# A change to a kernel

A Trainium2 kernel in raw Bass. Each change is traced through the code before it is run; then its result is given, and at the end why.

## The inputs

From the reference program:

~~~python
kernel_name = 'mk_xattn_seq_d2_seqx_r8_70f1e6'
~~~

The reference program's inputs, by name, type and shape:

~~~text
x: float32 [32, 64, 256]
ctx_2048: float32 [32, 64, 256]
mask_BxS2_ik0: int32 [32, 64]
L0_xattn_q_w: float32 [256, 256]
L0_xattn_q_b: float32 [256]
L0_xattn_kv_w: float32 [256, 512]
L0_xattn_kv_b: float32 [512]
L0_xattn_out_w: float32 [256, 256]
L0_xattn_out_b: float32 [256]
L0_xattn_postnorm_w: float32 [256]
L0_xattn_mlp_w1: float32 [256, 1024]
L0_xattn_mlp_b1: float32 [1024]
L0_xattn_mlp_w2: float32 [1024, 256]
L0_xattn_mlp_b2: float32 [256]
L1_xattn_gamma: float32 [64]
L1_xattn_beta: float32 [64]
L1_xattn_Wq: float32 [512, 64]
L1_xattn_bq: float32 [512]
L1_xattn_Wkv: float32 [1024, 64]
L1_xattn_bkv: float32 [1024]
L1_xattn_Wo: float32 [64, 512]
L1_xattn_bo: float32 [64]
~~~

## The kernel

This version passes the check below. Parts that the changes do not touch are left out, as marked.

~~~python
from contextlib import ExitStack
import concourse.bass as bass
from concourse import mybir
F32 = mybir.dt.float32
F32R = mybir.dt.float32r
BF16 = mybir.dt.bfloat16
I32 = mybir.dt.int32
ALU = mybir.AluOpType
ACT = mybir.ActivationFunctionType
AX = mybir.AxisListType
NB = 32
GB = 4
NG = NB // GB
# ... lines 14 to 19 stand in the diff
SMW = 823
class Engine:
    def __init__(self, sem):
        self.sem = sem
        self.n = 0
        self.todo = []
        self.seen = {}
    def do(self, emit, *after, inc=True):
        waits = []
        for t in after:
            if t is None:
                continue
            sem, v = t
            if self.seen.get(id(sem), 0) < v:
                self.seen[id(sem)] = v
                waits.append((sem, v))
        if inc:
            self.n += 1
        self.todo.append((waits, emit, self.sem if inc else None, 1))
        return (self.sem, self.n)
    def dma(self, emit, sem, count, *after):
        self.do(emit, *after, inc=False)
        waits, emit, _, _ = self.todo[-1]
        self.todo[-1] = (waits, emit, sem, 16)
        return (sem, 16 * count)
    def play(self, eng):
        for waits, emit, sem, k in self.todo:
            for s, v in waits:
                eng.wait_ge(s, v)
            if emit is None:
                continue
            ins = emit(eng)
            if sem is not None:
                ins.then_inc(sem, k)
def build(nc, hT, xn_d, ctx_d, msk_d, qw_d, kvw_d, ow_d, w1_d, w2_d, l1_d, sm_d, out_d):
    with ExitStack() as es:
        def sb(name, shape, dt=F32):
            return es.enter_context(nc.sbuf_tensor(name, shape, dt))
        def sem(name):
            return es.enter_context(nc.semaphore(name))
        bank = [es.enter_context(nc.psum_tensor(f"bank{i}", [128, 512], F32)) for i in range(8)]
        PE, VE, SC, PO, SY = (Engine(sem(n)) for n in ("s_pe", "s_ve", "s_sc", "s_po", "s_sy"))
        small = sb("small", [128, SMW])
        def sm(name):
            a, n = SM[name]
            return small[:, a:a + n]
# ... lines 66 to 70 left out
        w2 = [sb(f"w2{i}", [128, 8, 256], F32R) for i in range(2)]
        MM = [sb(f"MM{i}", [128, 512], F32R) for i in range(2)]
        WS = sb("WS", [128, 512], F32R)
        uu = sb("uu", [128, 8])
        cbias = sb("cbias", [128, 1])
        obt = sb("obt", [128, 256])
        mski = sb("mski", [1, GB, 64], I32)
        mrow = [sb(f"mrow{i}", [128, GB, 128], BF16) for i in range(2)]
        onesb = sb("onesb", [128, 128], BF16)
        hraw = sb("hraw", [128, 2, GB, 128])
        hh = [sb(f"hh{i}", [128, 2, GB, 128], F32R) for i in range(2)]
        xnat = sb("xnat", [128, 2, 256])
        xo = sb("xo", [128, 2, 256])
        kT = sb("kT", [128, 2, GB, 128])
        qT = sb("qT", [128, 2, GB, 64])
        vv = sb("vv", [128, GB, 256])
        QDb = sb("QDb", [128, 2, 2, 8, 64])
        QD = [QDb[:, i] for i in range(2)]
        E0 = [sb(f"E0{i}", [128, 8, 128]) for i in range(2)]
        PT0 = sb("PT0", [128, 8, 128])
        nm0 = [sb(f"nm0{i}", [128, 8]) for i in range(2)]
        sum0 = [sb(f"sum0{i}", [128, 8]) for i in range(2)]
        rs0 = [sb(f"rs0{i}", [128, 8]) for i in range(2)]
        tmpo = [sb(f"tmpo{i}", [128, 2, 64]) for i in range(2)]
        AO = sb("AO", [128, 2, GB, 64])
        aos = [sb(f"aos{i}", [128, 2, GB, 64], F32R) for i in range(2)]
# ... lines 97 to 101 left out
        hm = sb("hm", [128, 8, 256])
        gs = [sb(f"gs{i}", [128, 4, 256], F32R) for i in range(2)]
        X1 = [sb(f"X1{i}", [128, 256]) for i in range(4)]
        craw = sb("craw", [128, GB, 256])
        CH = [sb(f"CH{i}", [128, GB, 256], F32R) for i in range(2)]
        CL = [sb(f"CL{i}", [128, GB, 256], F32R) for i in range(2)]
# ... lines 108 to 115 left out
        bb = sb("bb", [128, 1])
        xnb = sb("xnb", [128, 2, 256])
        xnrm = [xnb[:, i] for i in range(2)]
        XS = [sb(f"XS{i}", [128, 256], F32R) for i in range(2)]
        QS = [sb(f"QS{i}", [128, 8, 256], F32R) for i in range(2)]
        VW = [sb(f"VW{i}", [128, 2, 512]) for i in range(2)]
        E1b = sb("E1b", [128, 4, 2, 256])
        E1 = [E1b[:, i] for i in range(4)]
        nm1 = [sb(f"nm1{i}", [128, 2]) for i in range(4)]
        sum1 = [sb(f"sum1{i}", [128, 2]) for i in range(4)]
        rs1 = [sb(f"rs1{i}", [128, 2]) for i in range(4)]
        PT1b = sb("PT1b", [128, 3, 2, 256])
        PT1 = [PT1b[:, i] for i in range(3)]
        sto = xnb[:, :, :]
        stk, stq = PT1b[:, 0:2], PT1b[:, 2]
        stw1 = hm[:, :, :].rearrange("p k n -> p (k n)").rearrange("p (k n) -> p k n", k=2)
# ... lines 132 to 152 stand in the diff
        def three(out, a, b, start, stop, *after, inc=False):
            mm(out, a[0], b[0], start, False, *after)
            mm(out, a[0], b[1], False, False)
            return mm(out, a[1], b[0], False, stop, inc=inc)
        def f(ap):
            return ap.bitcast(F32)
        d_sm, d_q, d_kv, d_o, d_w1, d_w2, d_l1, d_mk = (sem(n) for n in
                                                        ("d_sm", "d_q", "d_kv", "d_o", "d_w1", "d_w2", "d_l1", "d_mk"))
        d_h, d_x, d_c, d_out = sem("d_h"), sem("d_x"), sem("d_c"), [sem("d_out0"), sem("d_out1")]
        t_small = SY.dma(lambda e: e.dma_start(small[:, :], sm_d), d_sm, 1)
        free_hraw, free_x, free_craw = (), (), ()
        loads = {}
        def load_group(g, after_h=(), after_x=(), after_c=()):
            th = SY.dma(lambda e: e.dma_start(hraw[:, :, :, :], hT[g].rearrange("p (k b t) -> p k b t", k=2, b=GB)),
                        d_h, g + 1, *after_h)
            tx = SY.dma(lambda e: e.dma_start(xnat[:, :, :], xn_d[g].rearrange("(u p) s -> p u s", p=128)),
                        d_x, g + 1, *after_x)
            src = ctx_d[g * GB:(g + 1) * GB].rearrange("b c s -> c b s")
            SY.dma(lambda e: e.dma_start(craw[0:64, :, :], src), d_c, 2 * g + 1, *after_c)
            tc = SY.dma(lambda e: e.dma_start(craw[64:128, :, :], src), d_c, 2 * g + 2)
            tk_ = SY.dma(lambda e: e.dma_start(mski[:, :, :], msk_d[:, g * GB:(g + 1) * GB, :]), d_mk, g + 1)
            loads[g] = (th, tx, tc, tk_)
# ... lines 175 to 177 left out
        t_qw = SY.dma(lambda e: e.dma_start(stq[:, :, :], qw_d.rearrange("(k p) n -> p k n", p=128)), d_q, 1)
        t_ow = SY.dma(lambda e: e.dma_start(sto[:, :, :], ow_d.rearrange("(k p) n -> p k n", p=128)), d_o, 1)
        t_w1 = SY.dma(lambda e: e.dma_start(stw1[:, :, :], w1_d.rearrange("(k p) n -> p k n", p=128)), d_w1, 1)
        t_w2 = SY.dma(lambda e: e.dma_start(stage[:, :, :], w2_d.rearrange("(k p) n -> p k n", p=128)), d_w2, 1)
        t_l1 = SY.dma(lambda e: e.dma_start(l1w[:, :, :], l1_d.rearrange("w o n -> o w n")), d_l1, 1)
        def split(hi, lo, src, *after):
            t = VE.do(lambda e: e.tensor_copy(hi, src), *after)
            return VE.do(lambda e: e.tensor_tensor(lo, src, f(hi), ALU.subtract), t)
        t_ones = PO.do(lambda e: e.memset(onesb[:, :], 1.0))
        PO.do(lambda e: e.memset(mrow[0][:, :, :], 0.0))
        t_mz = PO.do(lambda e: e.memset(mrow[1][:, :, :], 0.0))
        t_hh0 = split(hh[0][:, :, :, :], hh[1][:, :, :, :], hraw[:, :, :, :], loads[0][0])
        t_wk = split(wk[0][:, :, :], wk[1][:, :, :], stk[:, 0, :, :], t_kvw)
        t_wv = split(wv[0][:, :, :], wv[1][:, :, :], stk[:, 1, :, :], t_kvw)
        t_wq = split(wq[0][:, :, :], wq[1][:, :, :], stq[:, :, :], t_qw)
# ... lines 193 to 204 stand in the diff
                        t_w1, t_small) for k in range(2)]
            ready["w1"] = split(w1[0][:, :, :], w1[1][:, :, :], stw1[:, :, :], *ts)
            ready["w2"] = split(w2[0][:, :, :], w2[1][:, :, :], stage[:, :, :], t_w2)
            yield
            W = l1w[:, :, :].rearrange("o w (h c) -> o w h c", h=8)
            def both(b, col, n, lhsT, rhs, start, stop, *after, inc=False):
# ... lines 211 to 224 stand in the diff
            for h in range(8):
                tU = both(bU, 8, 1, W[:, 3, h, :], bv[0:64, h:h + 1], False, h == 7, inc=h == 7)
# ... lines 227 to 243 stand in the diff
        def layer0(g):
            th, tx, tc, tkm = loads[g]
            t_mrow = VE.do(lambda e: e.tensor_scalar(mrow[g % 2][0:1, :, 0:64], mski[:, :, :], 0.0, NEG, ALU.is_equal,
                                                     ALU.mult), tkm, t_mz, qd_free[(GB - 1) % 2])
            if g == 0:
                thh = st["hh"]
# ... lines 250 to 293 stand in the diff
                [128, 2, 256]), ALU.add), tx, ready["obt"], *st["xo_free"])
            t_xb = PO.do(lambda e: e.tensor_tensor(xnat[:, :, :], xnat[:, :, :], sm("b2").unsqueeze(1).to_broadcast(
# ... lines 296 to 396 stand in the diff
                    ysq[:, :], yy[:, u, :], yy[:, u, :], 1.0 / 256, 0.0, ALU.mult, ALU.add, ss[:, u:u + 1]), t)
                t = tt
            t = VE.do(lambda e: e.tensor_scalar(rr[:, :], ss[:, :], 1e-6, None, ALU.add), t)
            t = PO.do(lambda e: e.tensor_tensor(rr[:, :], rr[:, :], sm("mh"), ALU.pow), t)
            yield
            for u in range(2):
# ... lines 403 to 456 stand in the diff
                                                         ALU.subtract), t1, *c_free[cs])
            yield
            if g + 1 < NG:
                load_group(g + 1, (thh,), (x1_ready[2 * g + 1],), (c_ready[g], t_mrow))
            yield
        xn_ready, qs_ready, vw_ready = {}, {}, {}
        xnrm_free, xs_free, qs_free, vw_free = [(), ()], [(), ()], [(), ()], [(), ()]
        def norm_pair(p):
# ... lines 465 to 481 stand in the diff
            t = VE.do(lambda e: e.tensor_tensor(mb[:, :], mu[:, :], aa[:, :], ALU.mult), t)
            t = VE.do(lambda e: e.tensor_tensor(bb[:, :], sm("beta"), mb[:, :], ALU.subtract), t)
            xn_ready[p] = VE.do(lambda e: e.tensor_scalar(xnrm[p % 2][:, :], x[:, :], aa[:, 0:1], bb[:, 0:1],
                                                          ALU.mult, ALU.add), t, *xnrm_free[p % 2])
            yield
        def prep(n):
            p, o, s, g, bg = n // 2, 64 * (n % 2), n % 2, n // GB, n % GB
            if n % 2 == 0:
# ... lines 490 to 542 stand in the diff
                t = mm(pb[:, i * 256:(i + 1) * 256], a, CL[g % 2][:, bg, :], False, True, inc=i == 1)
            if h == 7:
# ... lines 545 to 557 stand in the diff
            t = VE.do(lambda e: e.reciprocal(rs1[r][:, :], sum1[r][:, :]), hs["e", t_])
# ... lines 559 to 578 stand in the diff
            r3, s, c = t_ % 3, n % 2, 64 * (h % 2)
            o = OB[c:c + 64, s * 256:(s + 1) * 256]
            for j in range(2):
                t = mm(o, VW[s][:, j, h * 64:(h + 1) * 64], PT1[r3][:, j, :], h < 2 and j == 0, h >= 6 and j == 1,
                       hs["t", t_], vw_ready[n][j], o_free[0], inc=j == 1)
            pt1_free[r3] = t
            if h == 7:
                vw_free[s] = (t,)
                hs["v", n] = t
        def finish(n):
            p, a, s = n // 2, 64 * (n % 2), n % 2
            x = X1[p % 4]
            o = OB[:, s * 256:(s + 1) * 256]
            t = VE.do(lambda e: e.scalar_tensor_tensor(y1[p % 2][a:a + 64, :], o[a:a + 64, :], cbias[a:a + 64, 0:1],
                                                       x[a:a + 64, :], ALU.add, ALU.add), hs["v", n], yo_free[p % 2],
                      ready["u"])
            z = 64 - a
            t = VE.do(lambda e: e.tensor_tensor(y1[p % 2][a:a + 64, :], o[z:z + 64, :], y1[p % 2][a:a + 64, :],
                                                ALU.add), t, None)
            o_free[0] = t
            if s == 1:
# ... lines 600 to 643 stand in the diff
        def _(e):
            SY.play(e)
        @block.tensor
        def _(e):
            PE.play(e)
        @block.vector
        def _(e):
            VE.play(e)
        @block.scalar
        def _(e):
            SC.play(e)
        @block.gpsimd
        def _(e):
            PO.play(e)
def kernel(x, ctx_2048, mask_BxS2_ik0, L0_xattn_q_w, L0_xattn_q_b, L0_xattn_kv_w, L0_xattn_kv_b, L0_xattn_out_w,
# ... lines 659 to 667 left out
    h = np.concatenate([ctx, x], axis=1).reshape(NG, GB, 128, 2, 128)
    hT = asc(h.transpose(0, 4, 3, 1, 2)).reshape(NG, 128, 2 * GB * 128)
# ... lines 670 to 674 left out
    l1 = asc(np.stack([heads(L1_xattn_Wq), heads(wkv[0]), heads(wkv[1]), heads(np.asarray(L1_xattn_Wo).T)]))
# ... lines 676 to 679 left out
    put("qb", np.asarray(L0_xattn_q_b).reshape(2, 128).T)
    put("kb", kvb[:, 0].reshape(2, 128).T)
    put("vb", kvb[:, 1].reshape(2, 128).T)
    put("b1", np.asarray(L0_xattn_mlp_b1).reshape(8, 128).T)
    put("pw", np.asarray(L0_xattn_postnorm_w).reshape(2, 128).T)
# ... lines 685 to 690 left out
    put("bq", twice(np.asarray(L1_xattn_bq).reshape(8, 64).T))
    bkv = np.asarray(L1_xattn_bkv).reshape(2, 8, 64)
    put("bk", twice(bkv[0].T))
    put("bv", twice(bkv[1].T))
    p = np.arange(128)
    put("par", ((p[:, None] // 16) % 2 == np.arange(2)[None, :]).astype(np.float32))
    put("hm", (p[:, None] // 16 == np.arange(8)[None, :]).astype(np.float32))
# ... lines 698 to 701 left out
    put("avg", np.where(p[:, None] // 64 == p[None, :] // 64, np.float32(1 / 64), np.float32(0)))
    arrays = {
        "hT": hT, "xn": asc(x.reshape(NG, 256, 256)), "ctx": asc(ctx),
        "msk": asc(np.asarray(mask_BxS2_ik0)).reshape(1, NB, 64), "qw": asc(L0_xattn_q_w), "kvw": kvw,
        "ow": asc(L0_xattn_out_w), "w1": asc(L0_xattn_mlp_w1), "w2": asc(L0_xattn_mlp_w2), "l1": l1, "sm": small,
# ... lines 707 to 710 left out
    out = nc.dram_tensor("out_0", (NB, 64, 256), F32, kind="ExternalOutput").ap()
# ... lines 712 to 714 left out
~~~

## The check

Each version is built for the chip and then run in the instruction-level simulator with its race detector on. The run must end, and the outputs must be finite and agree with the reference within bounds. A version can fail by a data race, a semaphore race, a deadlock, NaN or inf, wrong values, a read of memory that it has not written, or a refusal by the build. The simulator fills memory that was never written with NaN and refuses most reads of bytes that still belong to an earlier tile. The race detector takes semaphore waits and drains, with what follows from them, as order. Queue order serves between TensorE's matmuls and transposes, except in the row-tile case below; on another engine it does not order a compute instruction's write after an earlier compute instruction's read, whatever the distance. It also counts as data races, when nothing orders them, two engines on one PSUM bank and 32-partition quadrant, reads included; two matmuls from different row tiles of one tiling mode into one bank and quadrant; and two Pool instructions in which different Q7 cores both read or both write the same 16 partitions, the cores being counted from each operand's start partition. A wait on an engine's compute instruction covers its earlier compute instructions. Most reads of SBUF or PSUM bytes last written under another tensor's name are refused, padding included.

## Change 1, to the kernel above

~~~diff
--- before.py
+++ after.py
@@ -14,6 +14,8 @@
 NH0 = 16
 NH1 = 8
 NEG = -1.0e30
+CFG = (105, 26, 2, 3, 4, 5, 6)
+PH = 1
 SM = dict(qb=(0, 2), kb=(2, 2), vb=(4, 2), b1=(6, 8), pw=(14, 2), gamma=(16, 1), beta=(17, 1),
           bo=(18, 1), bq=(19, 8), bk=(27, 8), bv=(35, 8), par=(43, 2), hm=(45, 8), ob=(53, 256), b2=(309, 256),
           ident=(565, 128), avg=(693, 128), mh=(821, 2))
@@ -132,21 +134,16 @@
         stage = QDb[:, :, :, :, :].rearrange("p a b c d -> p (a b c d)").rearrange("p (k n) -> p k n", k=8)
         l1w = E1b[0:64, :, :, :].rearrange("p w a n -> p w (a n)")
         y1 = [sb(f"y1{i}", [128, 256]) for i in range(2)]
-        class Ring:
+        class Banks:
             def __init__(self, banks):
-                self.banks = banks
-                self.free = [() for _ in banks]
-                self.i = 0
+                self.idle = [(b, ()) for b in banks]
             def take(self):
-                for _ in self.banks:
-                    k = self.i % len(self.banks)
-                    self.i += 1
-                    if self.free[k] is not None:
-                        break
-                fr, self.free[k] = self.free[k], None
-                return k, self.banks[k], fr
-        RS, RT, RG = Ring([bank[0], bank[1]]), Ring([bank[2], bank[3]]), Ring([bank[5], bank[6], bank[7]])
-        OB = bank[4]
+                b, after = self.idle.pop(0)
+                return b, after
+            def give(self, b, *after):
+                self.idle.append((b, after))
+        BK = Banks(bank[0:7])
+        OB = bank[7]
         def mm(out, lhsT, rhs, start, stop, *after, inc=False):
             return PE.do(lambda e: e.matmul(out, lhsT, rhs, start=start, stop=stop, skip_group_check=True), *after,
                          inc=inc)
@@ -193,12 +190,12 @@
         ready = {}
         def weights_late():
             ready["wo"] = split(wo[0][:, :, :], wo[1][:, :, :], sto[:, :, :], t_ow)
-            k, b, fr = RG.take()
+            b, fr = BK.take()
             vb = sm("vb")
             mm(b[:, 0:256], vb[:, 0:1].to_broadcast([128, 128]), sto[:, 0, :], True, False, t_ow, t_small, *fr)
             t = mm(b[:, 0:256], vb[:, 1:2].to_broadcast([128, 128]), sto[:, 1, :], False, True, inc=True)
             ready["obt"] = VE.do(lambda e: e.tensor_tensor(obt[:, :], b[:, 0:256], sm("ob"), ALU.add), t)
-            RG.free[k] = (ready["obt"],)
+            BK.give(b, ready["obt"])
             yield
             pw = sm("pw")
             ts = [VE.do(lambda e, k=k: e.tensor_scalar(stw1[:, k, :], stw1[:, k, :], pw[:, k:k + 1], None, ALU.mult),
@@ -211,14 +208,14 @@
                 for a in range(0, 128, 64):
                     t = mm(b[a:a + 64, col:col + n], lhsT, rhs, start, stop, *after, inc=inc and a == 64)
                 return t
-            k1, bM, f1 = RG.take()
+            bM, f1 = BK.take()
             for h in range(8):
                 tM = both(bM, h * 64, 64, W[:, 0, h, :], W[:, 1, h, :], h == 0, h == 7,
                         t_l1, *f1, inc=h == 7)
-            k2, bV, f2 = RG.take()
+            bV, f2 = BK.take()
             for h in range(8):
                 tV = both(bV, h * 64, 64, W[:, 2, h, :], W[:, 3, h, :], h == 0, h == 7, *f2, inc=h == 7)
-            k3, bU, f3 = RG.take()
+            bU, f3 = BK.take()
             bq, bv = sm("bq"), sm("bv")
             for h in range(8):
                 both(bU, h, 1, W[:, 1, h, :], bq[0:64, h:h + 1], h == 0, h == 7, t_small, *f3)
@@ -227,17 +224,18 @@
             t = VE.do(lambda e: e.tensor_scalar(MM[0][:, :], bM[:, :], 0.125, None, ALU.mult), tM)
             ready["M"] = VE.do(lambda e: e.scalar_tensor_tensor(MM[1][:, :], bM[:, :], 0.125, f(MM[0][:, :]),
                                                                 ALU.mult, ALU.subtract), t)
-            RG.free[k1] = (ready["M"],)
+            BK.give(bM, ready["M"])
             t1 = VE.do(lambda e: e.tensor_copy(WS[:, :], bV[:, :]), tV)
             ready["V"] = VE.do(lambda e: e.tensor_tensor(WS[64:128, :], bV[64:128, :], f(WS[64:128, :]),
                                                          ALU.subtract), t1)
-            RG.free[k2] = (ready["V"],)
+            BK.give(bV, ready["V"])
             VE.do(lambda e: e.tensor_scalar(uu[:, :], bU[:, 0:8], 0.125, None, ALU.mult), tU)
             ready["u"] = VE.do(lambda e: e.tensor_tensor(cbias[:, :], bU[:, 8:9], sm("bo"), ALU.add))
-            RG.free[k3] = (ready["u"],)
+            BK.give(bU, ready["u"])
             yield
         st = dict(hh=t_hh0, hh_free=(), kT_free=(), qT_free=(), vv_free=(), ao_free=(), aos_free=(), xo_free=(),
-                  yn_free=(), ynT_free=(), gs_free=(), hm_free=(), gl_free=())
+                  yn_free=(), ynT_free=(), hm_free=(), gl_free=())
+        st["gs_free", 0] = st["gs_free", 1] = None
         qd_free, e0_free, pt0_free = [None, None], [None, None], [None, None]
         x1_ready, x1_free = {}, [(), (), (), ()]
         c_ready, c_free = {}, [(), ()]
@@ -250,44 +248,50 @@
             else:
                 thh = split(hh[0][:, :, :, :], hh[1][:, :, :, :], hraw[:, :, :, :], th, *st["hh_free"])
             t_xo = None
+            yield
+            yield
             tk = []
             for m in range(2):
-                k, b, fr = RG.take()
+                b, fr = BK.take()
                 for kt in range(2):
                     a = [w[:, kt, m * 128:(m + 1) * 128] for w in wk]
                     t = three(b[:, :], a, [x[:, kt, :, :] for x in hh], kt == 0, kt == 1, thh, t_wk, *fr, inc=kt == 1)
+                yield
                 kb = sm("kb")
                 tk.append(SC.do(lambda e, m=m, b=b: e.activation(kT[:, m, :, :], b[:, :].rearrange(
                     "p (b t) -> p b t", b=GB), ACT.Identity, bias=kb[:, m:m + 1], scale=1.0), t, t_small,
                     *st["kT_free"]))
-                RG.free[k] = (tk[-1],)
-                yield
-            k, b, fr = RG.take()
+                BK.give(b, tk[-1])
+                yield
+            b, fr = BK.take()
             for m in range(2):
                 for kt in range(2):
                     a = [w[:, kt, m * 128:(m + 1) * 128] for w in wq]
                     t = three(b[:, m * 256:(m + 1) * 256], a, [x[:, kt, :, 64:128] for x in hh],
                               m == 0 and kt == 0, kt == 1, t_wq, *fr, inc=kt == 1)
+            yield
             for m in range(2):
                 qb = sm("qb")
                 tq = VE.do(lambda e, m=m, b=b: e.tensor_scalar(
                     qT[:, m, :, :], b[:, m * 256:(m + 1) * 256].rearrange("p (b t) -> p b t", b=GB),
                     qb[:, m:m + 1], 0.0625, ALU.add, ALU.mult), t, t_small, *st["qT_free"])
-            RG.free[k] = (tq,)
+            BK.give(b, tq)
             yield
             tv = []
             for u in range(2):
-                k, b, fr = RG.take()
+                b, fr = BK.take()
                 for i in range(2):
                     for kt in range(2):
                         a = [x[:, kt, 2 * u + i, :] for x in hh]
                         t = three(b[:, i * 256:(i + 1) * 256], a, [w[:, kt, :] for w in wv],
                                   i == 0 and kt == 0, kt == 1, t_wv, *fr, inc=i == 1 and kt == 1)
+                tlast = t
+                yield
                 tv.append(SC.do(lambda e, u=u, b=b: e.copy(
                     vv[:, 2 * u:2 * u + 2, :], b[:, :].rearrange("p (b n) -> p b n", b=2)), t, *st["vv_free"]))
-                RG.free[k] = (tv[-1],)
-                yield
-            st["hh_free"] = (t,)
+                BK.give(b, tv[-1])
+                yield
+            st["hh_free"] = (tlast,)
             if g == 0:
                 yield from weights_late()
             t_xo = PO.do(lambda e: e.tensor_tensor(xo[:, :, :], xnat[:, :, :], obt[:, :].unsqueeze(1).to_broadcast(
@@ -296,101 +300,112 @@
                 [128, 2, 256]), ALU.add), t_xo)
             yield
             tAO, keep = [], {}
-            def at_q(b):
+            def at_q(b, m):
                 r = b % 2
-                for m in range(2):
-                    t = PO.do(lambda e, m=m: e.tensor_tensor(
-                        QD[r][:, m, :, :], qT[:, m, b, :].unsqueeze(1).to_broadcast([128, 8, 64]),
-                        sm("hm").unsqueeze(2).to_broadcast([128, 8, 64]), ALU.mult), tq, qd_free[r], ready["w2"])
-                keep["qd", b] = t
-            def at_s(b, m):
+                keep["qd", b] = PO.do(lambda e: e.tensor_tensor(
+                    QD[r][:, m, :, :], qT[:, m, b, :].unsqueeze(1).to_broadcast([128, 8, 64]),
+                    sm("hm").unsqueeze(2).to_broadcast([128, 8, 64]), ALU.mult), tq, qd_free[r], ready["w2"])
+            def s_mm(b, m):
                 r = b % 2
-                if True:
-                    k, pb, fr = RG.take()
-                    mm(pb[:, :], onesb[:, :], mrow[g % 2][:, b, :].unsqueeze(1).to_broadcast([128, 4, 128]), True, False,
-                       t_mrow, t_ones, keep["qd", b], tk[m], *fr)
-                    for j in range(4):
-                        t = mm(pb[:, j * 128:(j + 1) * 128], QD[r][:, m, 2 * j:2 * j + 2, :], kT[:, m, b, :],
-                               False, j == 3, inc=j == 3)
-                    if m == 1:
-                        qd_free[r] = t
-                    t = VE.do(lambda e, m=m, pb=pb: e.tensor_reduce(
-                        nm0[r][:, 4 * m:4 * m + 4], pb[:, :].rearrange("p (j t) -> p j t", j=4), AX.X, ALU.max,
-                        negate=True), t, e0_free[r])
-                    for j in range(4):
-                        jj = 4 * m + j
-                        t2 = SC.do(lambda e, j=j, jj=jj, pb=pb: e.activation(
-                            E0[r][:, jj, :], pb[:, j * 128:(j + 1) * 128], ACT.Exp, bias=nm0[r][:, jj:jj + 1],
-                            scale=1.0, accum_out=sum0[r][:, jj:jj + 1]), t, e0_free[r])
-                    RG.free[k] = (t2,)
-                    keep["e", b, m] = t2
-            def at_n(b):
+                pb, fr = BK.take()
+                mm(pb[:, :], onesb[:, :], mrow[g % 2][:, b, :].unsqueeze(1).to_broadcast([128, 4, 128]), True, False,
+                   t_mrow, t_ones, keep["qd", b], tk[m], *fr)
+                for j in range(4):
+                    t = mm(pb[:, j * 128:(j + 1) * 128], QD[r][:, m, 2 * j:2 * j + 2, :], kT[:, m, b, :],
+                           False, j == 3, inc=j == 3)
+                if m == 1:
+                    qd_free[r] = t
+                keep["s", b] = (pb, t)
+            def s_max(b, m):
                 r = b % 2
-                t = VE.do(lambda e: e.reciprocal(rs0[r][:, :], sum0[r][:, :]), keep["e", b, 1])
+                pb, t = keep["s", b]
+                keep["m", b] = VE.do(lambda e: e.tensor_reduce(
+                    nm0[r][:, 4 * m:4 * m + 4], pb[:, :].rearrange("p (j t) -> p j t", j=4), AX.X, ALU.max,
+                    negate=True), t, e0_free[r])
+            def s_exp(b, m):
+                r = b % 2
+                pb, t = keep["s", b]
+                for j in range(4):
+                    jj = 4 * m + j
+                    t2 = SC.do(lambda e, j=j, jj=jj: e.activation(
+                        E0[r][:, jj, :], pb[:, j * 128:(j + 1) * 128], ACT.Exp, bias=nm0[r][:, jj:jj + 1],
+                        scale=1.0, accum_out=sum0[r][:, jj:jj + 1]), keep["m", b], e0_free[r])
+                BK.give(pb, t2)
+                keep["e", b] = t2
+            def at_n(b, m):
+                r, c = b % 2, slice(4 * m, 4 * m + 4)
+                t = VE.do(lambda e: e.reciprocal(rs0[r][:, c], sum0[r][:, c]), keep["e", b])
                 keep["n", b] = PO.do(lambda e: e.tensor_tensor(
-                    E0[r][:, :, :], E0[r][:, :, :], rs0[r][:, :].unsqueeze(2).to_broadcast([128, 8, 128]),
+                    E0[r][:, c, :], E0[r][:, c, :], rs0[r][:, c].unsqueeze(2).to_broadcast([128, 4, 128]),
                     ALU.mult), t)
-            def at_t(b, m):
+            def t_mm(b, m):
                 r = b % 2
-                k, pb, fr = RG.take()
+                pb, fr = BK.take()
                 for j in range(4):
                     t = PE.do(lambda e, j=j: e.transpose(pb[:, j * 128:(j + 1) * 128], E0[r][:, 4 * m + j, :],
                                                          sm("ident")), keep["n", b], *fr, inc=j == 3)
                 if m == 1:
                     e0_free[r] = t
+                keep["tp", b] = (pb, t)
+            def t_ev(b, m):
+                pb, t = keep["tp", b]
                 tt = SC.do(lambda e: e.copy(PT0[:, 4 * m:4 * m + 4, :], pb[:, :].rearrange(
                     "p (j t) -> p j t", j=4)), t, pt0_free[0])
-                RG.free[k] = (tt,)
-                keep["t", b, m] = tt
-            def at_v(b):
-                r = b % 2
-                k, pb, fr = RG.take()
+                BK.give(pb, tt)
+                keep["t", b] = tt
+            def v_mm(b):
+                pb, fr = BK.take()
                 for m in range(2):
                     for j in range(4):
                         t = mm(pb[32 * j:32 * j + 32, m * 128:(m + 1) * 128],
                                vv[:, b, 128 * m + 32 * j:128 * m + 32 * j + 32], PT0[:, 4 * m + j, :],
-                               m == 0, m == 1, tv[b // 2], keep["t", b, 1], *fr, inc=m == 1 and j == 3)
+                               m == 0, m == 1, tv[b // 2], keep["t", b], *fr, inc=m == 1 and j == 3)
                 pt0_free[0] = t
+                keep["o", b] = (pb, t)
+            def v_ev(b, which):
+                r = b % 2
+                pb, t = keep["o", b]
                 o = pb[:, 0:256].rearrange("p (m h q) -> p m h q", m=2, h=2)
                 par = sm("par")
-                t2 = SC.do(lambda e: e.activation(tmpo[r][:, :, :], o[:, :, 0, :], ACT.Copy, bias=0.0,
-                                                  scale=par[:, 0:1]), t, keep.get(("ao", b - 2)))
+                if which == 0:
+                    keep["o2", b] = SC.do(lambda e: e.activation(tmpo[r][:, :, :], o[:, :, 0, :], ACT.Copy, bias=0.0,
+                                                                 scale=par[:, 0:1]), t, keep.get(("ao", b - 2)))
+                    return
                 t3 = VE.do(lambda e: e.scalar_tensor_tensor(AO[:, :, b, :], o[:, :, 1, :], par[:, 1:2],
-                                                            tmpo[r][:, :, :], ALU.mult, ALU.add), t2, *st["ao_free"])
-                RG.free[k] = (t3,)
+                                                            tmpo[r][:, :, :], ALU.mult, ALU.add), keep["o2", b],
+                           *st["ao_free"])
+                BK.give(pb, t3)
                 keep["ao", b] = t3
-            for i in range(GB + 3):
-                if i < GB:
-                    at_q(i)
-                if 0 <= i - 2 < GB:
-                    at_n(i - 2)
-                yield
-                for m in range(2):
-                    if 0 <= i - 1 < GB:
-                        at_s(i - 1, m)
-                        yield
-                if 0 <= i - 2 < GB:
-                    for m in range(2):
-                        at_t(i - 2, m)
-                    yield
-                    at_v(i - 2)
-                    yield
+            micro = {0: lambda b: at_q(b, 0), 1: lambda b: at_q(b, 1), 5: lambda b: s_mm(b, 0),
+                     6: lambda b: s_max(b, 0), 7: lambda b: s_exp(b, 0), 8: lambda b: (at_n(b, 0), s_mm(b, 1)),
+                     9: lambda b: s_max(b, 1), 10: lambda b: s_exp(b, 1), 11: lambda b: at_n(b, 1),
+                     15: lambda b: t_mm(b, 0), 16: lambda b: t_ev(b, 0), 17: lambda b: t_mm(b, 1),
+                     18: lambda b: t_ev(b, 1), 19: lambda b: v_mm(b), 20: lambda b: v_ev(b, 0),
+                     21: lambda b: v_ev(b, 1)}
+            OFF = 9
+            for i in range(OFF * (GB - 1) + max(micro) + 1):
+                for b in range(GB):
+                    if i - OFF * b in micro:
+                        micro[i - OFF * b](b)
+                yield
             st["qT_free"] = (keep["qd", GB - 1],)
             st["kT_free"] = (qd_free[(GB - 1) % 2],)
             st["vv_free"] = (pt0_free[0],)
             t = split(aos[0][:, :, :, :], aos[1][:, :, :, :], AO[:, :, :, :], keep["ao", GB - 1], *st["aos_free"])
             st["ao_free"] = (t,)
             yield
-            k, pb, fr = RG.take()
+            yield
+            pb, fr = BK.take()
             for u in range(2):
                 for kt in range(2):
                     a = [x[:, kt, 2 * u:2 * u + 2, :] for x in aos]
                     t1 = three(pb[:, u * 256:(u + 1) * 256], a, [w[:, kt, :] for w in wo], u == 0 and kt == 0,
                                kt == 1, t, ready["wo"], *fr, inc=u == 1 and kt == 1)
             st["aos_free"] = (t1,)
+            yield
             t = VE.do(lambda e, pb=pb: e.tensor_tensor(yy[:, :, :], pb[:, :].rearrange("p (u n) -> p u n", u=2), xo[:, :, :],
                                                 ALU.add), t1, t_xo)
-            RG.free[k] = (t,)
+            BK.give(pb, t)
             st["xo_free"] = (t,)
             for u in range(2):
                 tt = VE.do(lambda e, u=u: e.tensor_tensor_reduce(
@@ -403,54 +418,68 @@
                 tn = VE.do(lambda e, u=u: e.tensor_scalar(yy[:, u, :], yy[:, u, :], rr[:, u:u + 1], None, ALU.mult),
                            t, *st["yn_free"])
             yield
-            k, pb, fr = RG.take()
+            yield
+            pb, fr = BK.take()
             for kt in range(2):
                 for u in range(2):
                     t = PE.do(lambda e, kt=kt, u=u, pb=pb: e.transpose(pb[:, kt * 256 + u * 128:kt * 256 + u * 128 + 128],
                                                                 yy[:, u, kt * 128:(kt + 1) * 128], sm("ident")),
                               tn, *fr, inc=kt == 1 and u == 1)
             st["yn_free"] = (t,)
+            yield
             src = pb[:, :].rearrange("p (k t) -> p k t", k=2)
             t1 = SC.do(lambda e: e.copy(ynT[0][:, :, :], src), t, *st["ynT_free"])
             tT = VE.do(lambda e: e.tensor_tensor(ynT[1][:, :, :], src, f(ynT[0][:, :, :]), ALU.subtract), t1)
-            RG.free[k] = (tT,)
+            BK.give(pb, tT)
+            yield
             yield
             b1 = sm("b1")
             for c in range(4):
-                k, pb, fr = RG.take()
+                pb, fr = BK.take()
                 for i in range(2):
                     m = 2 * c + i
                     for kt in range(2):
                         a = [w[:, kt, m * 128:(m + 1) * 128] for w in w1]
                         t = three(pb[:, i * 256:(i + 1) * 256], a, [x[:, kt, :] for x in ynT], i == 0 and kt == 0,
                                   kt == 1, tT, ready["w1"], *fr, inc=i == 1 and kt == 1)
+                st["ynT_free"] = (t,)
+                yield
                 th_ = VE.do(lambda e, c=c, pb=pb: e.tensor_tensor(
                     hm[:, 2 * c:2 * c + 2, :], pb[:, :].rearrange("p (i t) -> p i t", i=2),
                     b1[:, 2 * c:2 * c + 2].unsqueeze(2).to_broadcast([128, 2, 256]), ALU.add), t, *st["hm_free"])
-                RG.free[k] = (th_,)
-                yield
-            st["ynT_free"] = (t,)
+                BK.give(pb, th_)
+                yield
+            yield
+            yield
             tg = SC.do(lambda e: e.activation(hm[:, :, :], hm[:, :, :], ACT.Gelu_apprx_tanh), th_, *st["gl_free"])
             yield
-            k, pb, fr = RG.take()
-            for c in range(2):
-                t = VE.do(lambda e, c=c: e.tensor_copy(gs[0][:, :, :], hm[:, 4 * c:4 * c + 4, :]), tg, *st["gs_free"])
-                tgs = PO.do(lambda e, c=c: e.tensor_tensor(gs[1][:, :, :], hm[:, 4 * c:4 * c + 4, :],
-                                                           f(gs[0][:, :, :]), ALU.subtract), t)
-                yield
-                for u in range(2):
-                    for kt in range(4 * c, 4 * c + 4):
-                        a = [x[:, kt % 4, u * 128:(u + 1) * 128] for x in gs]
-                        t = three(pb[:, u * 256:(u + 1) * 256], a, [w[:, kt, :] for w in w2],
-                                  kt == 0 and u == 0, kt == 7, tgs, ready["w2"], *fr, inc=kt % 4 == 3)
-                st["gs_free"] = (t,)
-                yield
+            pb, fr = BK.take()
+            gs_ready = {}
+            for c in range(6):
+                if c >= 2:
+                    d = c - 2
+                    for u in range(2):
+                        for kt in range(2 * d, 2 * d + 2):
+                            a = [x[:, kt % 4, u * 128:(u + 1) * 128] for x in gs]
+                            t = three(pb[:, u * 256:(u + 1) * 256], a, [w[:, kt, :] for w in w2], kt == 0 and u == 0,
+                                      kt == 7, gs_ready[d], ready["w2"], *fr, inc=kt % 2 == 1)
+                    st["gs_free", d % 2] = t
+                    yield
+                if c < 4:
+                    z = slice(2 * (c % 2), 2 * (c % 2) + 2)
+                    t = VE.do(lambda e, c=c, z=z: e.tensor_copy(gs[0][:, z, :], hm[:, 2 * c:2 * c + 2, :]), tg,
+                              st["gs_free", c % 2])
+                    gs_ready[c] = PO.do(lambda e, c=c, z=z: e.tensor_tensor(
+                        gs[1][:, z, :], hm[:, 2 * c:2 * c + 2, :], f(gs[0][:, z, :]), ALU.subtract), t)
+                    yield
+            tgs = gs_ready[3]
+            yield
             st["hm_free"] = (tgs,)
             for u in range(2):
                 p = 2 * g + u
                 x1_ready[p] = VE.do(lambda e, u=u, p=p: e.tensor_tensor(
                     X1[p % 4][:, :], pb[:, u * 256:(u + 1) * 256], xnat[:, u, :], ALU.add), t, t_xb, *x1_free[p % 4])
-            RG.free[k] = (x1_ready[2 * g + 1],)
+            BK.give(pb, x1_ready[2 * g + 1])
             cs = g % 2
             t1 = VE.do(lambda e: e.tensor_copy(CH[cs][:, :, :], craw[:, :, :]), tc, *c_free[cs])
             c_ready[g] = PO.do(lambda e: e.tensor_tensor(CL[cs][:, :, :], craw[:, :, :], f(CH[cs][:, :, :]),
@@ -465,17 +494,19 @@
             x = X1[p % 4]
             t = VE.do(lambda e: e.bn_stats(st6[:, :], x[:, :]), x1_ready[p])
             tm = VE.do(lambda e: e.bn_aggr(mv[:, :], st6[:, :]), t)
-            k, pb, fr = RG.take()
+            yield
+            pb, fr = BK.take()
             t = mm(pb[:, 0:1], sm("avg"), mv[:, 0:1], True, True, tm, t_small, *fr, inc=True)
             yield
             tmu = VE.do(lambda e: e.tensor_copy(mu[:, :], pb[:, 0:1]), t)
             t = VE.do(lambda e: e.tensor_tensor(dd[:, :], mv[:, 0:1], mu[:, :], ALU.subtract), tmu)
             t = VE.do(lambda e: e.scalar_tensor_tensor(ee[:, :], dd[:, :], dd[:, 0:1], mv[:, 1:2], ALU.mult, ALU.add),
                       t)
+            yield
             t = mm(pb[:, 2:3], sm("avg"), ee[:, :], True, True, t, inc=True)
             yield
             t = VE.do(lambda e: e.tensor_scalar(rstd[:, :], pb[:, 2:3], 1e-5, None, ALU.add), t)
-            RG.free[k] = (t,)
+            BK.give(pb, t)
             t = PO.do(lambda e: e.tensor_tensor(rstd[:, :], rstd[:, :], sm("mh")[:, 0:1], ALU.pow), t)
             yield
             t = VE.do(lambda e: e.tensor_tensor(aa[:, :], rstd[:, :], sm("gamma"), ALU.mult), t)
@@ -490,53 +521,66 @@
                 yield from norm_pair(p)
             q = 64 - o
             xr = xnrm[p % 2]
+            yield
             t = SC.do(lambda e: e.copy(XS[s][o:o + 64, :], xr[o:o + 64, :]), xn_ready[p], *xs_free[s])
+            yield
             txs = VE.do(lambda e: e.tensor_tensor(XS[s][q:q + 64, :], xr[o:o + 64, :], f(XS[s][o:o + 64, :]),
                                                   ALU.subtract), t)
             if n % 2 == 1:
                 xnrm_free[p % 2] = (txs,)
             yield
+            yield
             ch, cl = CH[g % 2], CL[g % 2]
-            tv = []
-            for j in range(2):
-                k, pb, fr = RG.take()
-                mm(pb[:, :], ch[:, bg, j * 128:(j + 1) * 128], WS[:, :], True, False, ready["V"], c_ready[g], *fr)
-                t = mm(pb[:, :], cl[:, bg, j * 128:(j + 1) * 128], WS[:, :], False, True, inc=True)
-                E = (SC, VE)[j]
-                tv.append(E.do((lambda e, pb=pb: e.copy(VW[s][:, 0, :], pb[:, :])) if j == 0 else
-                               (lambda e, pb=pb: e.tensor_copy(VW[s][:, 1, :], pb[:, :])), t, *vw_free[s]))
-                RG.free[k] = (tv[-1],)
-            vw_ready[n] = tv
-            yield
             for c in range(2):
-                k, pb, fr = RG.take()
+                pb, fr = BK.take()
                 for i in range(2):
                     pr = 2 * c + i
                     sl = pb[:, i * 256:(i + 1) * 256]
                     mm(sl, MM[0][:, pr * 128:(pr + 1) * 128], XS[s][:, :], i == 0, False, txs, ready["M"],
                        ready["u"], *fr)
                     t = mm(sl, MM[1][:, pr * 128:(pr + 1) * 128], XS[s][:, :], False, True, inc=i == 1)
+                tlast = t
+                yield
+                yield
                 where = [(4 * c + j, 64 * (j % 2), pb[64 * (j % 2):64 * (j % 2) + 64, 256 * (j // 2):256 * (j // 2) + 256])
                          for j in range(4)]
-                for h, a, sl in where:
-                    th = SC.do(lambda e, h=h, a=a, sl=sl: e.activation(
-                        QS[s][a:a + 64, h, :], sl, ACT.Identity, bias=uu[a:a + 64, h:h + 1], scale=1.0),
-                        t, *qs_free[s])
-                for h, a, sl in where:
-                    z = 64 - a
-                    tl = VE.do(lambda e, h=h, a=a, z=z, sl=sl: e.scalar_tensor_tensor(
-                        QS[s][z:z + 64, h, :], sl, uu[a:a + 64, h:h + 1], f(QS[s][a:a + 64, h, :]), ALU.add,
-                        ALU.subtract), th, *qs_free[s])
-                    qs_ready[n, h] = tl
-                RG.free[k] = (tl,)
-                yield
-            xs_free[s] = (t,)
+                for d in range(2):
+                    for h, a, sl in where[2 * d:2 * d + 2]:
+                        th = SC.do(lambda e, h=h, a=a, sl=sl: e.activation(
+                            QS[s][a:a + 64, h, :], sl, ACT.Identity, bias=uu[a:a + 64, h:h + 1], scale=1.0),
+                            t, *qs_free[s])
+                    yield
+                for d in range(2):
+                    for h, a, sl in where[2 * d:2 * d + 2]:
+                        z = 64 - a
+                        tl = VE.do(lambda e, h=h, a=a, z=z, sl=sl: e.scalar_tensor_tensor(
+                            QS[s][z:z + 64, h, :], sl, uu[a:a + 64, h:h + 1], f(QS[s][a:a + 64, h, :]), ALU.add,
+                            ALU.subtract), th, *qs_free[s])
+                        qs_ready[n, h] = tl
+                    yield
+                BK.give(pb, tl)
+                yield
+            xs_free[s] = (tlast,)
+            while n >= 2 and ("v", n - 2) not in hs:
+                yield
+            tv = []
+            for j in range(2):
+                pb, fr = BK.take()
+                mm(pb[:, :], ch[:, bg, j * 128:(j + 1) * 128], WS[:, :], True, False, ready["V"], c_ready[g], *fr)
+                t = mm(pb[:, :], cl[:, bg, j * 128:(j + 1) * 128], WS[:, :], False, True, inc=True)
+                yield
+                E = (SC, VE)[j]
+                tv.append(E.do((lambda e, pb=pb: e.copy(VW[s][:, 0, :], pb[:, :])) if j == 0 else
+                               (lambda e, pb=pb: e.tensor_copy(VW[s][:, 1, :], pb[:, :])), t, *vw_free[s]))
+                BK.give(pb, tv[-1])
+            vw_ready[n] = tv
+            yield
         e1_free, pt1_free, hs = [None] * 4, [None] * 3, {}
         o_free, y1_free, yo_free = [None, None], [None, None], [None, None]
         def stage_s(t_):
             n, h = divmod(t_, 8)
             s, g, bg, r = n % 2, n // GB, n % GB, t_ % 4
-            k, pb, fr = RS.take()
+            pb, fr = BK.take()
             for i in range(2):
                 a = QS[s][:, h, i * 128:(i + 1) * 128]
                 mm(pb[:, i * 256:(i + 1) * 256], a, CH[g % 2][:, bg, :], i == 0, False, qs_ready[n, h], *fr)
@@ -545,13 +589,20 @@
                 qs_free[s] = (t,)
                 if bg == GB - 1:
                     hs["c", g] = t
-            t = VE.do(lambda e: e.tensor_reduce(nm1[r][:, :], pb[:, :].rearrange("p (i t) -> p i t", i=2), AX.X,
+            hs["s", t_] = (pb, t)
+        def stage_x(t_):
+            r = t_ % 4
+            pb, t = hs["s", t_]
+            hs["m", t_] = VE.do(lambda e: e.tensor_reduce(nm1[r][:, :], pb[:, :].rearrange("p (i t) -> p i t", i=2), AX.X,
                                                 ALU.max, negate=True), t, e1_free[r])
+        def stage_e(t_):
+            r = t_ % 4
+            pb, t = hs["s", t_]
             for i in range(2):
                 t2 = SC.do(lambda e, i=i: e.activation(E1[r][:, i, :], pb[:, i * 256:(i + 1) * 256], ACT.Exp,
                                                        bias=nm1[r][:, i:i + 1], scale=1.0,
-                                                       accum_out=sum1[r][:, i:i + 1]), t, e1_free[r])
-            RS.free[k] = (t2,)
+                                                       accum_out=sum1[r][:, i:i + 1]), hs["m", t_], e1_free[r])
+            BK.give(pb, t2)
             hs["e", t_] = t2
         def stage_n(t_):
             r = t_ % 4
@@ -559,20 +610,24 @@
             hs["n", t_] = PO.do(lambda e: e.tensor_tensor(
                 E1[r][:, :, :], E1[r][:, :, :], rs1[r][:, :].unsqueeze(2).to_broadcast([128, 2, 256]), ALU.mult), t)
         def stage_t(t_):
-            r, r3 = t_ % 4, t_ % 3
-            k, pb, fr = RT.take()
+            r = t_ % 4
+            pb, fr = BK.take()
             for j in range(2):
                 for i in range(2):
                     t = PE.do(lambda e, i=i, j=j: e.transpose(
                         pb[:, j * 256 + i * 128:j * 256 + i * 128 + 128], E1[r][:, i, j * 128:(j + 1) * 128],
                         sm("ident")), hs["n", t_], *fr, inc=i == 1 and j == 1)
             e1_free[r] = t
+            hs["tp", t_] = (pb, t)
+        def stage_u(t_):
+            r3 = t_ % 3
+            pb, t = hs["tp", t_]
             src = pb[:, :].rearrange("p (j t) -> p j t", j=2)
             if t_ % 4 == 3:
                 t2 = SC.do(lambda e: e.copy(PT1[r3][:, :, :], src), t, pt1_free[r3])
             else:
                 t2 = VE.do(lambda e: e.tensor_copy(PT1[r3][:, :, :], src), t, pt1_free[r3])
-            RT.free[k] = (t2,)
+            BK.give(pb, t2)
             hs["t", t_] = t2
         def stage_v(t_):
             n, h = divmod(t_, 8)
@@ -600,44 +655,51 @@
                 x1_free[p % 4] = (t,)
                 yo_free[p % 2] = SY.dma(lambda e: e.dma_start(out_d[2 * p:2 * p + 2].rearrange("b c s -> (b c) s"),
                                                               y1[p % 2][:, :]), d_out[p % 2], p // 2 + 1, t)
+        CH0, CH1, LE, LN, LT, LU, LV = CFG
+        left0, left1 = [], []
+        cnt=0
         for _ in layer0(0):
-            pass
+            cnt+=1
         for _ in prep(0):
             pass
-        bg0, bg1 = None, None
         T = NB * 8
-        n0 = 0
-        for t_ in range(T + 3):
+        stages = [(0, stage_s), (1, stage_x), (LE, stage_e), (LN, stage_n), (LT, stage_t), (LU, stage_u), (LV, stage_v)]
+        bg0, bg1, n0, done0, done1 = None, None, 100, 0, 0
+        for t_ in range(T + LV):
             n, h = divmod(t_, 8)
-            if t_ < T:
-                if h == 0 and n % GB == 0 and n // GB + 1 < NG:
+            if t_ < T and h == 0 and n % GB == 0:
+                if n // GB + 1 < NG:
                     if n // GB >= 1:
                         c_free[(n // GB + 1) % 2] = (hs["c", n // GB - 1],)
-                    bg0 = layer0(n // GB + 1)
-                stage_s(t_)
-            if 0 <= t_ - 1 < T:
-                stage_n(t_ - 1)
-            if bg0 is not None:
-                for _ in range(2):
-                    next(bg0, None)
-                if h == 7 and n % GB == GB - 2:
+                    bg0, done0 = layer0(n // GB + 1), 0
+            if t_ < T and h == 7 and n + 1 < NB:
+                pass
+            for i, (lag, step) in enumerate(stages):
+                if 0 <= t_ - lag < T:
+                    step(t_ - lag)
+                    if step is stage_v and (t_ - lag) % 8 == 7:
+                        finish((t_ - lag) // 8)
+                if bg0 is not None:
+                    at = 7 * (8 * (n % GB) + h) + i
+                    while done0 < CH0 * (at + 1) / 168:
+                        done0 += 1
+                        next(bg0, None)
+                if bg1 is not None and t_ < T:
+                    while done1 < CH1 * (7 * h + i - 7) / 42:
+                        done1 += 1
+                        next(bg1, None)
+                if step is stage_v and t_ < T and n + 1 < NB and h == 0:
+                    bg1, done1 = prep(n + 1), 0
+            if t_ < T and h == 7:
+                if bg1 is not None:
+                    for _ in bg1:
+                        left1.append(1)
+                    bg1 = None
+                if bg0 is not None and n % GB == GB - 2:
                     for _ in bg0:
-                        pass
+                        left0.append(1)
                     bg0 = None
-            if 0 <= t_ - 2 < T:
-                stage_t(t_ - 2)
-            if 0 <= t_ - 3 < T:
-                stage_v(t_ - 3)
-                if (t_ - 3) % 8 == 7:
-                    finish((t_ - 3) // 8)
-            if t_ < T and n + 1 < NB:
-                if h == 0:
-                    bg1 = prep(n + 1)
-                if h >= 1:
-                    next(bg1, None)
-                if h == 7:
-                    for _ in bg1:
-                        pass
+        pass
         SY.do(None, (d_out[0], 16 * (NB // 4)), (d_out[1], 16 * (NB // 4)), inc=False)
         block = es.enter_context(nc.Block())
         @block.sync
~~~

### Trace

1. Hunks in order.
- `CFG`, `PH` are added as constants.
- `Ring` (RS, RT, RG) becomes one FIFO `Banks` over `bank[0:7]`; `OB` moves from bank 4 to bank 7.
- `weights_late` takes and gives through `BK`; `gs_free` is split into two keys.
- layer0 projections gain yields; `tlast` feeds `hh_free`.
- Attention is cut into `micro` steps with `OFF = 9`; `at_n` works on halves of E0, sum0, rs0.
- Out projection, norm, MLP: `BK` and yields; gs is pipelined by halves of two k-tiles.
- norm_pair and prep: yields; the VW part moves last, behind a `while` on `hs["v", n-2]`.
- stage_s is split into s, x, e and stage_t into t, u; the main loop has lags 0,1,2,3,4,5,6.

2. Can `self.idle.pop(0)` meet an empty list? Foreground at trip t_: `stage_s(t_)` takes while t_-1 and t_-2 are still held, since `stage_e` gives at lag 2. One transpose bank (t_-5) is also held. That makes 3+1 = 4. After stage_e it is 3. `stage_t` takes (2+2 = 4), then `stage_u` gives, leaving 3. Foreground peak: 4.

3. Attention holds. Block-local holds are 5-6, 8-9, 15, 17 and 19-20, given at 7, 10, 16, 18 and 21. Blocks are 9 apart and lower b runs first. Locals 15 with 6: two. 17 with 8: two. 19 with 10: 19 takes, then 10 gives, so two briefly. 18 with 9: 18 gives, one remains. 20 with 11: one. 16 with 7: both give. 14 with 5: one. The peak is 2. The other layer0 sections hold one, and `weights_late` holds three (bM, bV, bU) with no foreground running.

4. prep holds one at a time: norm_pair's bank is given before the QS section takes, each QS bank is given before the next take, and the VW loop gives within each j. It holds none in the `while`. Total at most 4+2+1 = 7, with seven banks. The pop always finds one, with nothing to spare by this sum.

5. Does a reused bank wait for its readers? `s_mm`, `t_mm`, `v_mm`, `stage_s`, `stage_t` and prep all pass `*fr`. In stage_s's bank the readers are VE (`stage_x`) and SC (`stage_e`), and only t2 is given. SC waits on `hs["m", t_]`, so t2 implies that the VE read is done, and the two reads never overlap in one bank. `s_exp` has `keep["m", b]` likewise. In `v_ev` the VE read waits on `keep["o2", b]`. For QS, each VE op waits on `th`, by then the last of the four SC reads, so the split into d loops keeps this order.

6. Zero regions: each pool bank's first matmul has start over all its quadrants, except in `v_mm` and `both`; `v_mm` starts per 32-partition quadrant with m == 0, and its m == 1 columns find clear bits and overwrite, and `both` starts each 64-partition half at h == 0. norm_pair's second start clears only bits, and column 0 was read already (its wait chain passes through `tmu`). In OB, `h < 2 and j == 0` clears bits beside a finished half; `o_free[0]` orders it after finish's reads.

7. Does the `while` end when drained? prep(n+1) starts at t_ = 8n and needs `hs["v", n-1]`, set by stage_v(8(n-1)+7) at t_ = 8n+5. The forced drain comes at 8n+7. For n = 1 the condition is false at `n >= 2`. `vw_free[s]` is set just before `hs["v", n]`, so the VW writes evaluated afterwards carry the right wait.

8. Are free tokens recorded before they are used? E1 slot r: stage_t(t-4) at trip t sets `e1_free`; stage_x(t) runs at t+1 and stage_e(t) at t+2. PT1 slot t%3: stage_v(t-3) at trip t+3, stage_u(t) at t+5. rs1 at t+3: VE already waited on e1_free, whose PE instruction waited on PO's reading of rs1. qs_free for prep(n) was set at trip 8n-9, and prep(n) begins at 8n-8.

9. Attention slots. QD[r] is rewritten for b+2 at local 18, 19 of b; `qd_free[r]` is set at 8. E0[r] is rewritten at 25, nm0 at 24, `e0_free[r]` set at 17. PT0 is rewritten at 25 of b; `pt0_free` is set at 19. tmpo for b: `ao` of b-2 was recorded at local 3 of b, before 20. Across groups SC first waits on PE output that follows the aos split, which follows AO. The overwritten keys hold: "s" m=0 is consumed at 7 before 8; "tp" at 16 before 17; "e" at 8 before 10.

10. `at_n(b,0)` at 8 touches columns 0:4 of E0, rs0 and sum0; SC's exps for m=1 write 4:8. No overlap. t_mm waits on `keep["n", b]` for m=1, a later PO token that covers the first half.

11. gs halves: c=0 writes 0:2 and c=1 writes 2:4. At c=2, d=0 reads kt 0,1, setting `gs_free` 0 before the c=2 copy. At c=3, d=1 reads 2,3. c=4 and c=5 read kt 4,5 and 6,7 at indices 0,1 and 2,3. PO's lo write waits on the VE copy that waited on PE. At loop end t is the PE token of d=3, so x1 waits on the full sum. `hm_free` is gs_ready[3], which follows the VE reads through its wait.

12. Group boundaries. layer0(g+1) starts at 32g; `hs["c", g-1]` was recorded at 32g-1, and prep(4g-1)'s VW reads of CH were traced before that on PE. `x1_free` for the old slot is set by finish(4g-1) at 32g+5, while X1 is written near the end of the 105-step pace. layer0 is drained at n = 4g+2, h = 7; prep(4g+4), which needs c_ready and x1_ready, starts one n later.

13. Late binding: mm's operands are bound at call; `pb` in the stage and attention functions is local per call, and prep and layer0 lambdas use `pb=pb`. The X1 lambda lacks a default, but no later take in that layer0 rebinds pb. `src` in layer0 has one binding.

14. Deadlock: every wait names an instruction traced earlier, and each queue plays in trace order, so no cycle forms. Tail: range(T+6) ends at T+5, which runs stage_v(T-1) and finish(31). No SBUF tensor is added, so no space sum is needed. The 64-row matmuls of `both` keep to rows 0 to 63.

15. Weighing: no fault was found in the printed lines. The tightest point is the seven-bank pool, at most 7 by the sum 4+2+1, closed by `BK.give(pb, t2)` at lag 2 with `BK.give(pb, tt)` and `BK.give(pb, tl)`. The riskiest new access is PE's reuse of a shared bank after two readers, closed by `hs["m", t_]` in stage_e. The forecast is that the version passes.

Verdict before the run: it passes the check (chance of passing: 90 in 100).

### Result

The version passed the check.

## Why change 1 passed

A near version failed with a data race:

~~~text
RaceCondition: Single-core race (core 0)
READ(VW1) without proper synchronization with prior op WRITE(VW1) which is Activation instruction #184, but this READ is only synchronized with Activation instructions through #181.
Prior Instruction I-9598 : ACT TensorCopy wait:S[s_pe]>=157 out=[dt.float32@VW1_set:[[1024, 128], [1, 512]]] in=[dt.float32@bank2_set:[[512, 128], [1, 512]]]  update:S[s_sc]++1
Current Instruction I-1136 :  PE Matmult out=[dt.float32@bank7_set+33024:[[512, 64], [1, 256]]] in=[dt.float32@PT1b_set:[[1536, 128], [1, 256]], dt.float32@VW1_set+448:[[1024, 128], [1, 64]]] start_tensor_calc=False stop_tensor_calc=False tile_size=(128, 64) tile_position=(0, 64) 
~~~

From that version to this one:

~~~diff
--- before.py
+++ after.py
@@ -15,5 +15,5 @@
 NH1 = 8
 NEG = -1.0e30
-CFG = (110, 26, 2, 3, 4, 5, 6)
+CFG = (105, 26, 2, 3, 4, 5, 6)
 PH = 1
 SM = dict(qb=(0, 2), kb=(2, 2), vb=(4, 2), b1=(6, 8), pw=(14, 2), gamma=(16, 1), beta=(17, 1),
@@ -562,4 +562,6 @@
                 yield
             xs_free[s] = (tlast,)
+            while n >= 2 and ("v", n - 2) not in hs:
+                yield
             tv = []
             for j in range(2):
~~~

The easiest place to break is the reuse of `VW[s]`. `prep(n)` reads `*vw_free[s]` when its copies are emitted, but `vw_free[s] = (t,)` is set only by `stage_v` at `h == 7` of sequence n-2. With lag 6 that is trip 8(n-1)+5, inside the window where `prep(n)` advances. `while n >= 2 and ("v", n - 2) not in hs` makes `prep(n)` yield until the token exists.

The near version lacks that loop. For odd n `norm_pair` is skipped and 18 yields precede the VW part, so the ScalarE copy comes in the 20th `next`. With `CH1` = 26 that happens at h = 5, i = 3, while `stage_v` for the last head runs at h = 5, i = 6. The copy therefore carries an old token or none.

The message fits. The read is at `VW1_set+448` (head 7, j = 0) into bank 7, columns from 256 (s = 1), and the unordered write is the ACT copy into VW1. The first such pair, likely, is `prep(3)` against sequence 1. For even n, six more yields delay the copy to the 26th `next`, at h = 6, i = 6, so VW0 escapes. The change of 110 to 105 paces only `layer0`.

The rule, from the code and the checker's message: a wait covers only a token already recorded when the instruction is emitted.

On a chip. No chip run of this version is shown, and a pass in the simulator leaves that open.

The trace in hindsight. The forecast was right. Step 7 decided it: it places `hs["v", n-1]` at trip 8n+5, before the drain at 8n+7, and notes that `vw_free[s]` is set just before it. Recounted: 4+2+1 = 7 as an upper bound on the pool, the attention offsets, and the trips in steps 8 and 12 all hold.

Step 15 ranked bank reuse as the riskiest access. The near run shows the VW reuse broke first once its loop was missing, and step 7 had closed that without counting the yields of odd n. The pass settles the doubt about the bank pool: the pop always found a bank. No step rested on left-out lines.

To carry over. When paced generators emit instructions whose waits are read from a shared variable at emission, count the yields on every path, here odd n without `norm_pair`, and check that the last reader has recorded its token before the overwriting instruction is emitted.
